# A change to a kernel

A Trainium2 kernel in raw Bass. Each change is traced through the code before it is run; then its result is given, and at the end why.

## The inputs

From the reference program:

~~~python
kernel_name = 'mk_recurrent_d2_jaxref_r8_6fe09d'
~~~

The reference program's inputs, by name, type and shape:

~~~text
L0_attn_x: float32 [2, 512, 256]
L0_attn_norm_scale: float32 [256]
L0_attn_in_proj_w: float32 [256, 1284]
L0_attn_conv_weight: float32 [4, 512]
L0_attn_conv_bias: float32 [512]
L0_attn_A_log: float32 [4]
L0_attn_dt_bias: float32 [4]
L0_attn_D: float32 [512]
L0_attn_out_proj_w: float32 [512, 256]
L0_ffn_gate_w: float32 [8, 256]
L0_ffn_fc1_w: float32 [8, 704, 256]
L0_ffn_fc2_w: float32 [8, 704, 256]
L0_ffn_proj_w: float32 [8, 256, 704]
L1_attn_Wq: float32 [2048, 256]
L1_attn_Wk: float32 [512, 256]
L1_attn_Wv: float32 [512, 256]
L1_attn_Wo: float32 [256, 2048]
L1_ffn_gamma: float32 [256]
L1_ffn_beta: float32 [256]
L1_ffn_weight: float32 [256, 256]
L1_ffn_bias: float32 [256]
L1_ffn_alpha: float32 [256]
~~~

## The kernel

This version passes the check below. Parts that the changes do not touch are left out, as marked.

~~~python
import concourse.bass as bass
from concourse import mybir
from contextlib import ExitStack
F32 = mybir.dt.float32
F32R = mybir.dt.float32r
BF16 = mybir.dt.bfloat16
U32 = mybir.dt.uint32
P = 128
BATCH, SEQ, C = 2, 512, 256
T = BATCH * SEQ
NT = T // P
TB = SEQ // P
KC = C // P
HALF = SEQ
DI, NH = 512, 4
NCH = DI // P
PROJ = 2 * DI + NH + 2 * P
DT0 = 2 * DI
B0, C0 = DT0 + NH, DT0 + NH + P
TAPS = 4
E, I = 8, 704
FULL = I // P
TAIL = I - FULL * P
NTAIL = E * TAIL // P
WM = 3 * C
FC2, PJ = C, 2 * C
H, KVH, HD = 32, 8, 64
GQ = H // KVH
GW = GQ * HD + 2 * HD
NR = GQ + 1
PAIRS = BATCH * GQ // 2
NCOL = P * TB * (TB + 1) // 2
PARAMS = {}
# ... lines 34 to 38 left out
NPARAM = _at
NCONST = 3 * P + E
NCOMB = E + NTAIL
MASKED = -1e30
PROJS = [("ssm", m) for m in range(NCH)] + [("B", 0), ("C", 0)] + [("gate", m) for m in range(NCH)]
POFF = [P * j * (j + 1) // 2 for j in range(TB)]
SCORES = [[(0, 3, 0)], [(0, 2, 0), (0, 0, 3 * P)], [(0, 1, 0), (1, 1, 2 * P)], [(1, 3, 0)], [(1, 2, 0), (1, 0, 3 * P)]]
MASKS = [(3 * P, 3 * P), (2 * P, 2 * P), (P, 0), (3 * P, 3 * P), (2 * P, 2 * P)]
HEADS_AT = (3, 5)
TURNED = [[(0, 0, 0)], [(0, 1, 0), (0, 3, 3 * P)], [(1, 0, 0)], [(1, 1, 0), (1, 3, 3 * P)], [(0, 2, 0), (1, 2, 2 * P)]]
STEPS = 5 * PAIRS
LAG = 6
TO_V = 2
def schedule(last, this, prep_last, prep):
    ready = [(0, 1, "VQ", 0, 0)]
    for t in range(NT):
        n = 2 * t + STEPS - 2 * NT + 1
        ready += [(n, 8, "Q", t, 0), (n + 2, 8.2, "R", t, 0), (n + 5, 6.5, "X", t, 0), (n + 6, 6.5, "X", t, 1)]
    own = [(13, 0, "VO", 0, 0)]
    for r in range(PAIRS):
        for k in range(5):
            n = 5 * r + k
            own += [(n, 2, "S", r, k), (n, 4, "E", r, k), (n + LAG, 3, "T", r, k), (n + LAG + TO_V, 5, "A", r, k)]
        for h in range(2):
            own += [(5 * r + HEADS_AT[h], 5, "N", r, h)]
        own += [(5 * r + 4 + LAG + TO_V + 1, 1, "O", r, 0)]
    for b in range(BATCH):
        for m in range(KC):
            own += [(5 * (2 * b + 1) + 4 + LAG + TO_V + 3 + 2 * m, 8.5, "W", b * KC + m, 0)]
    picked = [(n - late * STEPS, p, late, op, i, k)
              for at, late, wanted in ((own, True, last), (ready, True, prep_last), (own, False, this), (ready, False, prep))
              for n, p, op, i, k in at if wanted and (n >= STEPS) == late]
    return [z[2:] for z in sorted(picked, key=lambda z: z[:2])]
PREP = []
for _late, _op, _i, _k in schedule(False, False, False, True):
    PREP += [(_op, _i, _k)] + ([("F", _i, 0)] if _op == "Q" and _i < 6 else [])
TAKEN_EARLY = sum(z[0] == "X" for z in PREP)
LATE_W = sum(z[1] == "W" for z in schedule(True, False, False, False))
def layered_kernel(nc, x, params, consts, select, rope, w_in, w_out, w_moe, w_moe_tail, w_qkv, w_o, w_sign, out):
    ALU = mybir.AluOpType
    ACT = mybir.ActivationFunctionType
    AX = mybir.AxisListType
    ctx = ExitStack()
    with ctx:
        def sem(name):
            return ctx.enter_context(nc.semaphore(name))
        def sb(name, shape, dt=F32, scope=ctx):
            return scope.enter_context(nc.sbuf_tensor(name, shape, dt))
        bank = [ctx.enter_context(nc.psum_tensor(f"bank{i}", [P, HALF], F32)) for i in range(8)]
        cst = sb("cst", [P, NCONST])
        ident, upto, after = cst[:, 0:P], cst[:, P:2 * P], cst[:, 2 * P:3 * P]
# ... lines 90 to 100 left out
        def col(name, i=0):
            return par[:, PARAMS[name][0] + i:PARAMS[name][0] + i + 1]
        def cols(name):
            return par[:, PARAMS[name][0]:PARAMS[name][0] + PARAMS[name][1]]
# ... lines 105 to 130 left out
        BT = sb("BT", [P, T], F32, s1)
        CT = sb("CT", [P, T], F32, s1)
# ... lines 133 to 168 left out
        s3 = ExitStack()
        prob = sb("prob", [P, 2, 2, NCOL], F32, s3)
        before = prob[:, :, :, :].rearrange("p s h n -> p (s h n)")
# ... lines 172 to 189 left out
        id_r = sb("id_r", [P, P], F32R, s3)
        rot = sb("rot", [P, 2, NR, HD], F32, s3)
        qkr = sb("qkr", [P, 2, NR, HD], F32, s3)
        qk_hl = sb("qk_hl", [P, 2, NR + 1, 2, HD], F32R, s3)
        qT = sb("qT", [P, 2, GQ, T], F32R, s3)
        kT = sb("kT", [P, 2, 2, T], F32R, s3)
        v_hi = sb("v_hi", [P, 2, NT, 3 * HD], F32R, s3)
        v_lo = sb("v_lo", [P, 2, NT, 3 * HD], F32R, s3)
        nmax = sb("nmax", [P, 2, 2, TB], F32, s3)
        rsum = sb("rsum", [P, 2, 2, TB], F32, s3)
        rinv = sb("rinv", [P, 2, 2, TB], F32, s3)
        p_hi = sb("p_hi", [P, 4, HALF], F32R, s3)
        p_lo = sb("p_lo", [P, 4, HALF], F32R, s3)
        o_hi = sb("o_hi", [P, 2, 2, HALF], F32R, s3)
        o_lo = sb("o_lo", [P, 2, 2, HALF], F32R, s3)
        s3.close()
        def sems(names):
            return (sem(n) for n in names.split())
        x_in = [sem(f"x_in{b}") for b in range(BATCH)]
        par_in, cst_in, w_in_in, w_out_in, sel_in, wsg_in, rope_in, qkv_in, wo_in, out_done = sems(
# ... lines 210 to 229 left out
        wcen_ready, wsign_ready, wsT_full, wsT_ready, sign_ready, sign_full, ab_ready, g1_ready, mask_ready, vpad_ready = sems(
            "wcen_ready wsign_ready wsT_full wsT_ready sign_ready sign_full ab_ready g1_ready mask_ready vpad_ready")
        qkvhi_done, qkvlo_done, wohi_done, wolo_done, qkv_full, v_hi_done, b6_free, turned, rope_done = sems(
            "qkvhi_done qkvlo_done wohi_done wolo_done qkv_full v_hi_done b6_free turned rope_done")
        qkhi_done, qklo_done, tq_full, tq_taken = sems("qkhi_done qklo_done tq_full tq_taken")
        score_full, max_ready, exp_done, rinv_ready, prob_ready, pt_full, phi_done, plo_done, av_done = sems(
            "score_full max_ready exp_done rinv_ready prob_ready pt_full phi_done plo_done av_done")
        ohi_done, olo_done, wo_full = sems("ohi_done olo_done wo_full")
        ends = {}
        def end_phase(eng):
            k = ends[eng.engine] = ends.get(eng.engine, 0) + 1
            eng.drain().then_inc(phase_done, 1)
            eng.wait_ge(phase_done, 5 * k)
        def stepper(eng, signal):
            n = [0]
            def then(ins):
                n[0] += 1
                ins.then_inc(signal, 1)
                eng.wait_ge(signal, n[0])
            return then
        vec = nc.vector
        TT, TS, STT = vec.tensor_tensor, vec.tensor_scalar, vec.scalar_tensor_tensor
        pool = nc.gpsimd
        mm = nc.tensor.matmul
        block = ctx.enter_context(nc.Block())
        def carried(c):
            return c - c // TB
# ... lines 257 to 293 left out
        def _(dve):
            then = stepper(dve, vstep)
            def norm_stats(src, ready=None):
                for t in range(NT):
                    if ready:
                        ready(t)
                    ins = vec.bn_stats(stats[:, t, :], src[:, t, :])
                    ins.then_inc(stat_ready, 1)
                dve.wait_ge(stat_ready, NT * norms[0] + NT)
                for t in range(NT):
                    ins = vec.bn_aggr(mv[:, t, :], stats[:, t, :])
                    ins.then_inc(aggr_ready, 1)
                dve.wait_ge(aggr_ready, NT * norms[0] + NT)
                norms[0] += 1
            norms = [0]
            roots = [0]
            def rsqrt_asked(src, eps):
                TS(root_arg, src, eps, None, ALU.add).then_inc(var_ready, 1)
            def rsqrt_made(dst):
                roots[0] += 1
                dve.wait_ge(root_ready, roots[0])
                then(vec.reciprocal(dst, root))
                then(TT(sv[:, 3, :], root_arg, dst, ALU.mult))
                then(TT(sv[:, 3, :], sv[:, 3, :], dst, ALU.mult))
                then(TS(sv[:, 3, :], sv[:, 3, :], -0.5, 1.5, ALU.mult, ALU.add))
                then(TT(dst, dst, sv[:, 3, :], ALU.mult))
            def rsqrt(dst, src, eps):
                rsqrt_asked(src, eps)
                rsqrt_made(dst)
# ... lines 323 to 332 left out
            for src, scale, ready in ((h_tok, sv[:, 7, :], h_ready), (xn_tok, rstd, xn_ready)):
                for t in range(NT):
                    TS(src[:, t, :], x_tok[:, t, :], mv[:, t, 0:1], scale[:, t:t + 1], ALU.subtract, ALU.mult).then_inc(ready, 1)
            for k in range(KC * BATCH):
                b, c = k // KC, k % KC
# ... lines 338 to 381 left out
            def weigh_experts():
                dve.wait_ge(e2_ready, 1)
                then(TS(pr[:, 2, :], pr[:, 1, :], 1.0, None, ALU.add))
                then(vec.reciprocal(pr[:, 3, :], pr[:, 2, :]))
                then(TT(pr[:, 4, :], pr[:, 1, :], pr[:, 3, :], ALU.mult))
                for k in range(2):
                    then(TT(onehot[:, :, k, :], onehot[:, :, k, :],
                            pr[:, 3 + k, :].unsqueeze(2).to_broadcast([P, NT, E]), ALU.mult))
                then(TT(cmb[:, :, :], onehot[:, :, 0, :], onehot[:, :, 1, :], ALU.add))
                then(vec.tensor_copy(cmb_h[:, :, :], cmb[:, :, :]))
                then(vec.tensor_copy(cmb_hl[:, :, 0:E], cmb_h[:, :, :].bitcast(F32)))
                TT(cmb_hl[:, :, E:2 * E], cmb[:, :, :], cmb_h[:, :, :].bitcast(F32), ALU.subtract).then_inc(comb_ready, 1)
# ... lines 394 to 412 left out
            def lower_y(c):
                ts = slice(c * P, (c + 1) * P)
                dve.wait_ge(y_hi_done, c + 1)
                TT(y_lo[:, :, ts], gate[:, :, ts], y_hi[:, :, ts].bitcast(F32), ALU.subtract).then_inc(y_lo_done, 1)
            def residual(b):
                cs = slice(b * HALF, (b + 1) * HALF)
                for m in range(KC):
                    dve.wait_ge(s_full, b * KC + m + 1)
                    TT(sT[:, m, cs], bank[6 * (1 - b) + m][:, :], xnT[:, m, cs], ALU.add).then_inc(s_part, 1)
            def scan_front(c):
# ... lines 423 to 432 left out
                xt = bank[3][:, :].rearrange("p (h q) -> p h q", h=NH)
                TT(x_dt[:, c % 2, :, :], xt, dt[:, c, :].unsqueeze(2).to_broadcast([P, NH, P]), ALU.mult).then_inc(xdt_ready, 1)
                TT(x_end[:, c % 2, :, :], xt, w_end[:, c % 2, :].unsqueeze(2).to_broadcast([P, NH, P]), ALU.mult).then_inc(xend_ready, 1)
            def scan_back(c):
                ts = slice(c * P, (c + 1) * P)
# ... lines 438 to 442 left out
                if c % TB:
                    TT(state[:, :, :], state[:, :, :], added, ALU.add).then_inc(state_ready, 1)
                else:
                    vec.tensor_copy(state[:, :, :], added).then_inc(state_ready, 1)
# ... lines 447 to 466 left out
            def expert(e, chunks):
                for i in range(chunks):
                    for s in range(2):
                        u = e * (2 * FULL) + (2 * i + s)
                        dve.wait_ge(ab_full, u + 1)
                        dve.wait_ge(weighted, u + 1)
                        TT(act_h[:, s, :], act_c[:, s, :], bank[2 + s][:, :], ALU.mult).then_inc(h_made, 1)
                        dve.wait_ge(hhi_done, u + 1)
                        TT(h_lo[:, s, :], act_h[:, s, :], h_hi[:, s, :].bitcast(F32), ALU.subtract).then_inc(hlo_done, 1)
            with dve.Fori(0, E) as e:
                expert(e, FULL)
# ... lines 478 to 483 left out
            for n in range(NT // 2):
                dve.wait_ge(back_full, n + 1)
                xt2 = x_tok[:, 2 * n:2 * n + 2, :]
                TT(xt2, xt2, bank[n][:, :].rearrange("p (t c) -> p t c", c=C), ALU.add).then_inc(x_ready, 1)
            end_phase(dve)
            norm_stats(x_tok)
            rsqrt(rstd, mv[:, :, 1], 1e-5)
            for t in range(NT):
                TS(xn1[:, t, :], x_tok[:, t, :], mv[:, t, 0:1], rstd[:, t:t + 1], ALU.subtract, ALU.mult).then_inc(xn_ready, 1)
            for k in range(KC * BATCH):
                b, c = k // KC, k % KC
                cs = slice(b * HALF, (b + 1) * HALF)
                dve.wait_ge(hi_done, 2 * KC * BATCH + k + 1)
                TT(xnT_lo[:, c, cs], bank[k][:, :], xnT_hi[:, c, cs].bitcast(F32), ALU.subtract).then_inc(lo_done, 1)
            def gating(part):
                if part == 0:
                    dve.wait_ge(xn_ready, 2 * NT)
                    norm_stats(xn1)
                    rsqrt_asked(mv[:, :, 1], 1e-5)
                elif part == 1:
                    rsqrt_made(rrms)
                    for t in range(NT):
                        TS(xn2[:, t, :], xn1[:, t, :], mv[:, t, 0:1], rrms[:, t:t + 1], ALU.subtract, ALU.mult).then_inc(h_ready, 1)
                elif part == 2:
                    dve.wait_ge(wsg_in, 16)
                    then(vec.reduce_sum(wst[:, :, 0:1], wsg[:, :, :], axis=AX.X))
                    then(TS(wst[:, :, 1:2], wst[:, :, 0:1], 1.0 / C, None, ALU.mult))
                    for m in range(KC):
                        TS(wcen[:, m, :], wsg[:, m, :], wst[:, m, 1:2], None, ALU.subtract).then_inc(wcen_ready, 1)
                    TT(ab[:, :], cols("alpha"), cols("bias"), ALU.mult).then_inc(ab_ready, 1)
            def prep_v(g, a, t, qk_bank):
                tt = g * NT + t
                sl, hd2 = t % 2, HD // 2
                cosv = rp[:, t % TB, 0, :].unsqueeze(1).to_broadcast([P, NR, HD])
                sinv = rp[:, t % TB, 1, :].unsqueeze(1).to_broadcast([P, NR, HD])
                qk = qk_bank[:, 0:NR * HD].rearrange("p (h d) -> p h d", d=HD)
                dve.wait_ge(v_hi_done, tt + 1)
                if not isinstance(tt, int) or tt > 1:
                    dve.wait_ge(qklo_done, tt - 1)
                TT(qkr[:, sl, :, :], qk, cosv, ALU.mult)
                TT(rot[:, sl, :, 0:hd2], qk[:, :, hd2:HD], sinv[:, :, 0:hd2], ALU.mult)
                TT(rot[:, sl, :, hd2:HD], qk[:, :, 0:hd2], sinv[:, :, hd2:HD], ALU.mult).then_inc(turned, 1)
                TT(v_lo[:, a, t, HD:2 * HD], qk_bank[:, NR * HD:GW], v_hi[:, a, t, HD:2 * HD].bitcast(F32),
                   ALU.subtract).then_inc(b6_free, 1)
            def attend(now, now_set, steps):
                for late, op, i, k in steps:
                    g, a = (now - 1, 1 - now_set) if late else (now, now_set)
                    q = g * PAIRS + i
                    u = q * 5 + k
                    if op == "S":
                        bk = bank[(i + k) % 2]
                        dve.wait_ge(score_full, u + 1)
                        segs = SCORES[k]
                        if k == 2:
                            vec.tensor_reduce(out=nmax[:, i % 2, :, 1:2], in_=bk[:, :].rearrange("p (h n) -> p h n", h=2),
                                              op=ALU.max, axis=AX.X, negate=True).then_inc(max_ready, 1)
                        else:
                            for h, j, at in segs:
                                ins = vec.tensor_reduce(out=nmax[:, i % 2, h, j:j + 1], in_=bk[:, at:at + (j + 1) * P],
                                                        op=ALU.max, axis=AX.X, negate=True)
                            ins.then_inc(max_ready, 1)
                    elif op == "N":
                        dve.wait_ge(exp_done, q * 5 + (HEADS_AT[k] + 2))
                        vec.reciprocal(rinv[:, i % 2, k, :], rsum[:, i % 2, k, :]).then_inc(rinv_ready, 1)
                    elif op == "T":
                        b_ = (i + k) % 4
                        dve.wait_ge(phi_done, u + 1)
                        TT(p_lo[:, b_, :], bank[2 + b_ % 2][:, :], p_hi[:, b_, :].bitcast(F32), ALU.subtract).then_inc(plo_done, 1)
                    elif op == "O":
                        b, m = i // 2, i % 2
                        dve.wait_ge(ohi_done, q + 1)
                        TT(o_lo[:, b, m, :], bank[4 + m][:, :], o_hi[:, b, m, :].bitcast(F32), ALU.subtract).then_inc(olo_done, 1)
                    elif op == "W":
                        b, m = i // KC, i % KC
                        cs = slice(b * HALF, (b + 1) * HALF)
                        dve.wait_ge(wo_full, g * (BATCH * KC) + (i + 2))
                        TT(sT[:, m, cs], sT[:, m, cs], bank[6][:, :], ALU.add).then_inc(b6_free, 1)
                    elif op == "Q":
                        prep_v(g + 1, 1 - a, i, bank[6])
            dve.wait_ge(rope_in, 16)
            for op, i, k in PREP:
                if op == "Q":
                    prep_v(0, 0, i, bank[i % 3])
                elif op == "F":
                    gating(i)
            dve.wait_ge(vpad_ready, 5)
            attend(0, 0, schedule(False, True, True, True))
            with dve.Fori(0, KVH // 2 - 1) as gp:
                for a in range(2):
                    attend(gp * 2 + (1 + a), 1 - a, schedule(True, True, True, True))
            attend(KVH - 1, 1, schedule(True, True, True, False))
            attend(KVH, 0, schedule(True, False, False, False))
# ... lines 576 to 581 left out
            for n in range(NT // 2):
                dve.wait_ge(back_full, NT // 2 + n + 1)
                xt2 = x_tok[:, 2 * n:2 * n + 2, :]
                TT(xt2, xt2, bank[n][:, :].rearrange("p (t c) -> p t c", c=C), ALU.add).then_inc(x_ready, 1)
        @block.scalar
        def _(act):
            actv = nc.scalar.activation
            def root(n):
                act.wait_ge(var_ready, n + 1)
                actv(sv[:, 2, :], sv[:, 0, :], ACT.Sqrt).then_inc(root_ready, 1)
# ... lines 592 to 634 left out
            def upper_y(c):
                ts = slice(c * P, (c + 1) * P)
                act.wait_ge(y_ready, c + 1)
                actv(y_hi[:, :, ts], gate[:, :, ts], ACT.Copy).then_inc(y_hi_done, 1)
# ... lines 639 to 668 left out
            def split_hi(slot, n, arrived):
                act.wait_ge(slot_in[slot], arrived)
                act.wait_ge(hslot_free, n * 2 + 2)
                actv(w_hi[:, slot, :], wraw[:, slot, :], ACT.Copy).then_inc(whi_done, 1)
# ... lines 673 to 678 left out
            def expert(e, chunks, tail_next):
                for i in range(chunks):
                    for s in range(2):
                        u = e * (2 * FULL) + (2 * i + s)
                        act.wait_ge(ab_full, u + 1)
                        actv(act_s[:, s, :], bank[s][:, :], ACT.Silu).then_inc(silu_done, 1)
                        if s == 0 and (i + 2 < chunks or tail_next):
                            j = i + 2
                            split_hi(j % FULL, e * FULL + j, (e + (1 + j // FULL)) * 16)
                        act.wait_ge(h_made, u + 1)
                        act.wait_ge(hslot_free, u + (2 * FULL - 1))
                        actv(h_hi[:, s, :], act_h[:, s, :], ACT.Copy).then_inc(hhi_done, 1)
# ... lines 691 to 710 left out
            def gating(part):
                if part == 0:
                    root(3)
                elif part == 2:
                    for m in range(KC):
                        act.wait_ge(wcen_ready, m + 1)
                        actv(wsg[:, m, :], wcen[:, m, :], ACT.Sign).then_inc(wsign_ready, 1)
                elif part == 3:
                    for k in range(KC * BATCH):
                        b, c = k // KC, k % KC
                        act.wait_ge(tr_full, 3 * KC * BATCH + k + 1)
                        actv(signT[:, c, b * HALF:(b + 1) * HALF], bank[4 + k % 3][:, :], ACT.Sign, scale=col("gamma", c),
                             bias=col("beta", c)).then_inc(sign_ready, 1)
                elif part == 4:
                    act.wait_ge(wsT_full, 1)
                    actv(wsT[:, :, :], bank[4 + KC * BATCH % 3][:, :].rearrange("p (k o) -> p k o", k=KC), ACT.Copy).then_inc(wsT_ready, 1)
                elif part == 5:
                    act.wait_ge(ab_ready, 1)
                    for n in range(KC * BATCH):
                        m, s = n // 2, n % 2
                        act.wait_ge(sign_full, n + 1)
                        actv(g1T[:, m, s * HALF:(s + 1) * HALF], bank[4 + (KC * BATCH + 1 + n) % 3][:, :], ACT.Silu,
                             scale=col("alpha", m), bias=ab[:, m:m + 1]).then_inc(g1_ready, 1)
            def weights_q(g):
                act.wait_ge(qkv_in, g * 16 + 16)
                if not isinstance(g, int) or g:
                    act.wait_ge(qkv_full, g * NT)
                actv(qkv_hi[:, :, :], qkv_raw[:, :, :], ACT.Copy).then_inc(qkvhi_done, 1)
            def prep_copy(g, a, t, qk_bank):
                tt = g * NT + t
                act.wait_ge(qkv_full, tt + 1)
                if t == 0 and not (isinstance(g, int) and g <= 1):
                    act.wait_ge(av_done, (g - 1) * STEPS + (4 - STEPS // 2))
                if t == TB and not (isinstance(g, int) and g <= 1):
                    act.wait_ge(av_done, (g - 1) * STEPS + 4)
                actv(v_hi[:, a, t, HD:2 * HD], qk_bank[:, NR * HD:GW], ACT.Copy).then_inc(v_hi_done, 1)
            def prep_hi(g, t):
                tt = g * NT + t
                act.wait_ge(rope_done, tt + 1)
                if not isinstance(tt, int) or tt > 1:
                    act.wait_ge(tq_full, tt * 2 - 2)
                actv(qk_hl[:, t % 2, 0:NR, 0, :], qkr[:, t % 2, :, :], ACT.Copy)
                actv(qk_hl[:, t % 2, NR, 0, :], qkr[:, t % 2, GQ, :], ACT.Copy).then_inc(qkhi_done, 1)
            def prep_take(g, a, t, k, turn_bank):
                tt = g * NT + t
                act.wait_ge(tq_full, tt * 2 + (1 + k))
                dst = qT[:, a, :, t * P:(t + 1) * P] if k == 0 else kT[:, a, :, t * P:(t + 1) * P]
                n = GQ if k == 0 else 2
                actv(dst, turn_bank[:, 0:n * P].rearrange("p (h n) -> p h n", n=P), ACT.Copy,
                     scale=1.0 if k == 0 else HD ** -0.5).then_inc(tq_taken, 1)
            def attend(now, now_set, steps):
                for late, op, i, k in steps:
                    g, a = (now - 1, 1 - now_set) if late else (now, now_set)
                    q = g * PAIRS + i
                    u = q * 5 + k
                    if op == "E":
                        bk = bank[(i + k) % 2]
                        act.wait_ge(max_ready, u + 1)
                        if k == 0 and (not isinstance(g, int) or q > 1):
                            act.wait_ge(pt_full, q * 5 - 5)
                        for h, j, at in SCORES[k]:
                            ins = actv(prob[:, i % 2, h, POFF[j]:POFF[j] + (j + 1) * P], bk[:, at:at + (j + 1) * P], ACT.Exp,
                                       bias=nmax[:, i % 2, h, j:j + 1], accum_out=rsum[:, i % 2, h, j:j + 1])
                        ins.then_inc(exp_done, 1)
                    elif op == "T":
                        b_ = (i + k) % 4
                        act.wait_ge(pt_full, u + 1)
                        act.wait_ge(av_done, u + 1)
                        actv(p_hi[:, b_, :], bank[2 + b_ % 2][:, :], ACT.Copy).then_inc(phi_done, 1)
                    elif op == "O":
                        b, m = i // 2, i % 2
                        act.wait_ge(av_done, q * 5 + 9)
                        if m == 0 and not (isinstance(g, int) and b * KC + g * (BATCH * KC) <= 1):
                            act.wait_ge(wo_full, g * (BATCH * KC) + (b * KC - 1))
                        actv(o_hi[:, b, m, :], bank[4 + m][:, :], ACT.Copy).then_inc(ohi_done, 1)
                    elif op == "VO":
                        act.wait_ge(wo_in, g * 16 + 16)
                        act.wait_ge(wo_full, g * (BATCH * KC) + 1)
                        actv(wo_hi[:, :, :], wo_raw[:, :, :], ACT.Copy).then_inc(wohi_done, 1)
                    elif op == "VQ":
                        weights_q(g + 1)
                    elif op == "Q":
                        prep_copy(g + 1, 1 - a, i, bank[6])
                    elif op == "R":
                        prep_hi(g + 1, i)
                    elif op == "X":
                        prep_take(g + 1, 1 - a, i, k, bank[7])
            act.sem_inc(exp_done, 2)
            act.wait_ge(vpad_ready, 4)
            for op, i, k in PREP:
                if op == "Q":
                    prep_copy(0, 0, i, bank[i % 3])
                elif op == "R":
                    prep_hi(0, i)
                elif op == "X":
# ... lines 806 to 815 left out
        def _(gp_):
            GT = pool.tensor_tensor
            gp_.wait_ge(w_in_hi_done, 1)
            GT(w_in_lo[:, :, :], w_in_sb[:, :, :], w_in_hi[:, :, :].bitcast(F32), ALU.subtract).then_inc(w_in_ready, 1)
            gp_.wait_ge(w_out_hi_done, 1)
            GT(w_out_lo[:, :, :], w_out_sb[:, :, :], w_out_hi[:, :, :].bitcast(F32), ALU.subtract).then_inc(w_out_ready, 1)
            def first_tap(b):
                for m in range(NCH):
                    gp_.wait_ge(ssm_in, b * NCH + m + 1)
                    pool.tensor_scalar(xs[:, m, b * HALF:(b + 1) * HALF], ssm[:, m, TAPS - 1:TAPS - 1 + SEQ],
                                       col("conv_w", m * TAPS + TAPS - 1), col("conv_b", m), ALU.mult, ALU.add).then_inc(conv_start, 1)
            for b in range(BATCH):
                first_tap(b)
            gp_.wait_ge(dt_ready, 1)
            def decay(c):
                if c > 1:
                    gp_.wait_ge(decay_full, c - 1)
                GT(decay_in[:, c % 2, :, :], upto.unsqueeze(1).to_broadcast([P, NH, P]),
                   dts[:, 7, c, :].unsqueeze(2).to_broadcast([P, NH, P]), ALU.mult).then_inc(decay_ready, 1)
            decay(0)
            for c in range(NT):
                ts = slice(c * P, (c + 1) * P)
                if c + 1 < NT:
                    decay(c + 1)
                gp_.wait_ge(exps_ready, c + 1)
                gp_.wait_ge(cbm_ready, c + 1)
                if c > 1:
                    gp_.wait_ge(y_full, c - 1)
                GT(mix[:, c % 2, :, :], within[:, c % 2, :, :], cbm[:, c % 2, :].unsqueeze(1).to_broadcast([P, NH, P]),
                   ALU.mult).then_inc(mix_ready, 1)
# ... lines 846 to 849 left out
            def split_lo(slot, n):
                gp_.wait_ge(whi_done, n + 1)
                GT(w_lo[:, slot, :], wraw[:, slot, :], w_hi[:, slot, :].bitcast(F32), ALU.subtract).then_inc(wlo_done, 1)
            split_lo(0, 0)
            split_lo(1, 1)
            gp_.wait_ge(spread_a, NCOMB)
            gp_.wait_ge(spread_v, NCOMB)
            def expert(e, chunks, tail_next):
                for i in range(chunks):
                    which = bass.ds(e, 1) if chunks == FULL else slice(E + i, E + i + 1)
                    for s in range(2):
                        u = e * (2 * FULL) + (2 * i + s)
                        gp_.wait_ge(silu_done, u + 1)
                        gp_.sem_inc(silu_seen, 1)
                        GT(act_c[:, s, :], act_s[:, s, :], comb[:, which, s * HALF:(s + 1) * HALF].rearrange("p a n -> p (a n)"),
                           ALU.mult).then_inc(weighted, 1)
                        if s == 0 and (i + 2 < chunks or tail_next):
                            split_lo((i + 2) % FULL, e * FULL + (i + 2))
            with gp_.Fori(0, E) as e:
                expert(e, FULL, True)
            expert(E, NTAIL, False)
            end_phase(gp_)
            pool.memset(v_hi[:, :, :, 0:HD].bitcast(F32), 0.0).then_inc(vpad_ready, 1)
            pool.memset(v_hi[:, :, :, 2 * HD:3 * HD].bitcast(F32), 0.0).then_inc(vpad_ready, 1)
            pool.memset(v_lo[:, :, :, 2 * HD:3 * HD].bitcast(F32), 0.0).then_inc(vpad_ready, 1)
            pool.memset(v_lo[:, :, :, 0:HD].bitcast(F32), 0.0).then_inc(vpad_ready, 1)
            pool.memset(sT[:, :, :], 0.0).then_inc(vpad_ready, 1)
            def weights_q(g):
                gp_.wait_ge(qkvhi_done, g + 1)
                GT(qkv_lo[:, :, :], qkv_raw[:, :, :], qkv_hi[:, :, :].bitcast(F32), ALU.subtract).then_inc(qkvlo_done, 1)
            def prep_rope(g, t):
                tt = g * NT + t
                gp_.wait_ge(turned, tt + 1)
                GT(qkr[:, t % 2, :, :], qkr[:, t % 2, :, :], rot[:, t % 2, :, :], ALU.add).then_inc(rope_done, 1)
            def prep_lo(g, t):
                tt = g * NT + t
                gp_.wait_ge(qkhi_done, tt + 1)
                GT(qk_hl[:, t % 2, 0:NR, 1, :], qkr[:, t % 2, :, :], qk_hl[:, t % 2, 0:NR, 0, :].bitcast(F32),
                   ALU.subtract).then_inc(qklo_done, 1)
            def attend(now, now_set, steps):
                for late, op, i, k in steps:
                    g, a = (now - 1, 1 - now_set) if late else (now, now_set)
                    q = g * PAIRS + i
                    if op == "N":
                        gp_.wait_ge(rinv_ready, q * 2 + (k + 1))
                        for j in range(TB):
                            seg = prob[:, i % 2, k, POFF[j]:POFF[j] + (j + 1) * P]
                            ins = GT(seg, seg, rinv[:, i % 2, k, j:j + 1].to_broadcast([P, (j + 1) * P]), ALU.mult)
                        ins.then_inc(prob_ready, 1)
                    elif op == "VO":
                        gp_.wait_ge(wohi_done, g + 1)
                        GT(wo_lo[:, :, :], wo_raw[:, :, :], wo_hi[:, :, :].bitcast(F32), ALU.subtract).then_inc(wolo_done, 1)
                    elif op == "VQ":
                        weights_q(g + 1)
                    elif op == "Q":
                        prep_rope(g + 1, i)
                    elif op == "R":
                        prep_lo(g + 1, i)
# ... lines 908 to 920 left out
        def _(pe):
            def tr(dst, src):
                return nc.tensor.transpose(dst, src, ident)
            def split3(dst, w_h, w_l, m_h, m_l, start, stop):
                mm(dst, w_l, m_h, start=start, stop=False)
                mm(dst, w_h, m_l, start=False, stop=False)
                return mm(dst, w_h, m_h, start=False, stop=stop)
# ... lines 928 to 971 left out
            def out_product(b):
                cs = slice(b * HALF, (b + 1) * HALF)
                pe.wait_ge(w_out_ready, 1)
                pe.wait_ge(y_lo_done, (b + 1) * TB)
                for m in range(KC):
                    for k in range(NCH):
                        ins = split3(bank[6 * (1 - b) + m][:, :], w_out_hi[:, k, m * P:(m + 1) * P], w_out_lo[:, k, m * P:(m + 1) * P],
                                     y_hi[:, k, cs], y_lo[:, k, cs], k == 0, k == NCH - 1)
                    ins.then_inc(s_full, 1)
# ... lines 981 to 983 left out
            def scan_front(c):
# ... lines 985 to 991 left out
                mm(bank[0][:, :], after, dec, start=True, stop=True)
                mm(bank[1][:, :], ones[:, :], dec, start=True, stop=True).then_inc(decay_full, 1)
                if c:
                    pe.wait_ge(cbm_ready, c)
                mm(bank[2][:, 0:P], BT[:, ts], CT[:, ts], start=True, stop=True).then_inc(cb_full, 1)
                pe.wait_ge(xs_ready, (c // TB + 1) * NCH)
                if c:
# ... lines 999 to 1046 left out
            def in_products(slot, s):
                cs = slice(s * HALF, (s + 1) * HALF)
                for bk, at in ((bank[s], 0), (bank[2 + s], FC2)):
                    for c in range(KC):
                        w = slice(at + c * P, at + (c + 1) * P)
                        ins = split3(bk[:, :], w_hi[:, slot, w], w_lo[:, slot, w], xnT_hi[:, c, cs], xnT_lo[:, c, cs],
                                     c == 0, c == KC - 1)
                ins.then_inc(ab_full, 1)
# ... lines 1055 to 1057 left out
            def expert(e, chunks, tail_next):
                for i in range(chunks):
                    for s in range(2):
                        u = e * (2 * FULL) + (2 * i + s)
                        if i + 1 < chunks or tail_next:
                            if s == 0:
                                pe.wait_ge(wlo_done, e * FULL + (i + 2))
                            pe.wait_ge(h_made, u + 1)
                            in_products((i + 1) % FULL, s)
                        pe.wait_ge(hlo_done, u + 1)
                        last = chunks == NTAIL and i == chunks - 1
                        for m in range(KC):
                            w = slice(PJ + m * P, PJ + (m + 1) * P)
                            ins = split3(bank[4 + 2 * m + s][:, :], w_hi[:, i, w], w_lo[:, i, w], h_hi[:, s, :], h_lo[:, s, :], False, last)
                        ins.then_inc(hslot_free, 1)
# ... lines 1073 to 1082 left out
            def turn_norm(k, src, ready, bk):
                b, c = k // KC, k % KC
                pe.wait_ge(ready, NT + (b + 1) * TB)
                for t in range(TB):
                    ins = tr(bk[:, t * P:(t + 1) * P], src[:, b * TB + t, c * P:(c + 1) * P])
                ins.then_inc(tr_full, 1)
# ... lines 1089 to 1091 left out
            def gating(part):
                if part == 3:
                    for k in range(KC * BATCH):
                        if k >= 3:
                            pe.wait_ge(sign_ready, k - 2)
                        turn_norm(k, xn2, h_ready, bank[4 + k % 3])
                elif part == 4:
                    pe.wait_ge(wsign_ready, KC)
                    pe.wait_ge(sign_ready, KC * BATCH - 2)
                    for k in range(KC):
                        for m in range(KC):
                            ins = tr(bank[4 + KC * BATCH % 3][:, (k * KC + m) * P:(k * KC + m + 1) * P], wsg[:, m, k * P:(k + 1) * P])
                    ins.then_inc(wsT_full, 1)
                elif part == 5:
                    pe.wait_ge(wsT_ready, 1)
                    pe.wait_ge(sign_ready, KC * BATCH)
                    for n in range(KC * BATCH):
                        m, s = n // 2, n % 2
                        if n >= 3:
                            pe.wait_ge(g1_ready, n - 2)
                        for c in range(KC):
                            ins = mm(bank[4 + (KC * BATCH + 1 + n) % 3][:, :], wsT[:, c, m * P:(m + 1) * P],
                                     signT[:, c, s * HALF:(s + 1) * HALF], start=c == 0, stop=c == KC - 1)
                        ins.then_inc(sign_full, 1)
            def prep_qkv(g, t, event, qk_bank):
                if t == 0:
                    pe.wait_ge(qkvlo_done, g + 1)
                if not isinstance(event, int) or event > 0:
                    pe.wait_ge(b6_free, event)
                for c in range(KC):
                    ts = slice(t * P, (t + 1) * P)
                    ins = split3(qk_bank[:, 0:GW], xnT_hi[:, c, ts], xnT_lo[:, c, ts], qkv_hi[:, c, :], qkv_lo[:, c, :],
                                 c == 0, c == KC - 1)
                ins.then_inc(qkv_full, 1)
            def prep_turn(g, t, k, ahead, turn_bank):
                tt = g * NT + t
                if k == 0:
                    pe.wait_ge(qklo_done, tt + 1)
                if not isinstance(tt, int) or tt * 2 + k > ahead:
                    pe.wait_ge(tq_taken, tt * 2 + (k - ahead))
                flat = qk_hl[:, t % 2, :, :, :].rearrange("p h a d -> p (h a d)")
                for j in range(GQ if k == 0 else 2):
                    at = j * P if k == 0 else GQ * P + j * HD
                    ins = mm(turn_bank[:, j * P:(j + 1) * P], flat[:, at:at + P], id_r[:, :], start=True, stop=True)
                ins.then_inc(tq_full, 1)
            def attend(now, now_set, steps):
# ... lines 1138 to 1142 left out
                for late, op, i, k in steps:
# ... lines 1144 to 1160 left out
                    elif op == "T":
                        if k in (0, 2):
                            pe.wait_ge(prob_ready, q * 2 + (1 if k == 0 else 2))
                        pe.wait_ge(plo_done, u + 1)
                        for h, j, at in TURNED[k]:
                            for r in range(j, TB):
                                ins = tr(bank[2 + (i + k) % 2][:, at + (r - j) * P:at + (r - j + 1) * P],
                                         prob[:, i % 2, h, POFF[r] + j * P:POFF[r] + (j + 1) * P])
                        ins.then_inc(pt_full, 1)
                    elif op == "A":
                        pe.wait_ge(plo_done, u + 3)
                        if k == 0:
                            pe.wait_ge(olo_done, q + 1)
                        b_ = (i + k) % 4
                        for h, j, at in TURNED[k]:
                            n = (TB - j) * P
                            dst = bank[4 + i % 2][:, j * P:j * P + n]
                            vs = slice(HD, 3 * HD) if h == 0 else slice(0, 2 * HD)
                            last = k == 4 and h == 1
                            ins = split3(dst, v_hi[:, a, b * TB + j, vs], v_lo[:, a, b * TB + j, vs], p_hi[:, b_, at:at + n],
                                         p_lo[:, b_, at:at + n], k == 0, last)
                        ins.then_inc(av_done, 1)
                    elif op == "W":
                        m = i % KC
                        b = i // KC
                        pe.wait_ge(wolo_done, g + 1)
                        pe.wait_ge(olo_done, g * PAIRS + (2 * b + 4))
                        pe.wait_ge(b6_free, event + done6)
                        done6 += 1
                        for c in range(2):
                            ins = split3(bank[6][:, :], wo_hi[:, c, m * P:(m + 1) * P], wo_lo[:, c, m * P:(m + 1) * P],
                                         o_hi[:, b, c, :], o_lo[:, b, c, :], c == 0, c == 1)
                        ins.then_inc(wo_full, 1)
                    elif op == "Q":
                        prep_qkv(g + 1, i, event + done6, bank[6])
                        done6 += 1
                    elif op == "X":
                        prep_turn(g + 1, i, k, 0, bank[7])
            pe.sem_inc(plo_done, 2)
            pe.sem_inc(olo_done, 2)
            pe.sem_inc(av_done, 4)
            pe.sem_inc(wo_full, 1)
            pe.wait_ge(mask_ready, 3)
            for op, i, k in PREP:
                if op == "Q":
                    prep_qkv(0, i, i - 2, bank[i % 3])
# ... lines 1207 to 1230 left out
    after = p[:, None] > p[None, :]
# ... lines 1232 to 1245 left out
def kernel(**inputs):
# ... lines 1247 to 1250 left out
    def by_column(v):
        return v.reshape(-1, P).T
    def rows(v):
        return np.broadcast_to(v, (P, v.shape[0]))
# ... lines 1255 to 1264 left out
    def chunks(f, n):
        return f.reshape(n, P, KC, P).transpose(0, 3, 2, 1).reshape(n, P, C)
# ... lines 1267 to 1282 left out
    args = [nc.dram_tensor(k, v.shape, mybir.dt.from_np(v.dtype), kind="ExternalInput").ap() for k, v in sent.items()]
    args.append(nc.dram_tensor("out_x", (T, C), F32, kind="ExternalOutput").ap())
# ... lines 1285 to 1288 left out
~~~

## The check

Each version is built for the chip and then run in the instruction-level simulator with its race detector on. The run must end, and the outputs must be finite and agree with the reference within bounds. A version can fail by a data race, a semaphore race, a deadlock, NaN or inf, wrong values, a read of memory that it has not written, or a refusal by the build. The simulator fills memory that was never written with NaN and refuses most reads of bytes that still belong to an earlier tile.

## Change 1, to the kernel above

~~~diff
--- before.py
+++ after.py
@@ -45,7 +45,7 @@
 SCORES = [[(0, 3, 0)], [(0, 2, 0), (0, 0, 3 * P)], [(0, 1, 0), (1, 1, 2 * P)], [(1, 3, 0)], [(1, 2, 0), (1, 0, 3 * P)]]
 MASKS = [(3 * P, 3 * P), (2 * P, 2 * P), (P, 0), (3 * P, 3 * P), (2 * P, 2 * P)]
 HEADS_AT = (3, 5)
-TURNED = [[(0, 0, 0)], [(0, 1, 0), (0, 3, 3 * P)], [(1, 0, 0)], [(1, 1, 0), (1, 3, 3 * P)], [(0, 2, 0), (1, 2, 2 * P)]]
+TURNED = [[(0, 0, 0)], [(0, 1, 0), (0, 3, 3 * P)], [(0, 2, 0), (1, 2, 2 * P)], [(1, 0, 0)], [(1, 1, 0), (1, 3, 3 * P)]]
 STEPS = 5 * PAIRS
 LAG = 6
 TO_V = 2
@@ -61,10 +61,11 @@
             own += [(n, 2, "S", r, k), (n, 4, "E", r, k), (n + LAG, 3, "T", r, k), (n + LAG + TO_V, 5, "A", r, k)]
         for h in range(2):
             own += [(5 * r + HEADS_AT[h], 5, "N", r, h)]
-        own += [(5 * r + 4 + LAG + TO_V + 1, 1, "O", r, 0)]
+        own += [(5 * r + 2 + LAG + TO_V + 1, 1, "O", r, 0), (5 * r + 4 + LAG + TO_V + 1, 1, "O", r, 1)]
+        own += [(5 * r + 4 + LAG + TO_V + 2, 1, "H", r, 0)]
     for b in range(BATCH):
         for m in range(KC):
-            own += [(5 * (2 * b + 1) + 4 + LAG + TO_V + 3 + 2 * m, 8.5, "W", b * KC + m, 0)]
+            own += [(5 * (2 * b + 1) + 4 + LAG + TO_V + 4 + 2 * m, 8.5, "W", b * KC + m, 0)]
     picked = [(n - late * STEPS, p, late, op, i, k)
               for at, late, wanted in ((own, True, last), (ready, True, prep_last), (own, False, this), (ready, False, prep))
               for n, p, op, i, k in at if wanted and (n >= STEPS) == late]
@@ -193,13 +194,14 @@
         qk_hl = sb("qk_hl", [P, 2, NR + 1, 2, HD], F32R, s3)
         qT = sb("qT", [P, 2, GQ, T], F32R, s3)
         kT = sb("kT", [P, 2, 2, T], F32R, s3)
-        v_hi = sb("v_hi", [P, 2, NT, 3 * HD], F32R, s3)
-        v_lo = sb("v_lo", [P, 2, NT, 3 * HD], F32R, s3)
+        v_hl = sb("v_hl", [P, 2, NT, 3, HD], F32R, s3)
         nmax = sb("nmax", [P, 2, 2, TB], F32, s3)
         rsum = sb("rsum", [P, 2, 2, TB], F32, s3)
         rinv = sb("rinv", [P, 2, 2, TB], F32, s3)
         p_hi = sb("p_hi", [P, 4, HALF], F32R, s3)
         p_lo = sb("p_lo", [P, 4, HALF], F32R, s3)
+        half = sb("half", [P, HALF], F32, s3)
+        o_sum = sb("o_sum", [P, 2, HALF], F32, s3)
         o_hi = sb("o_hi", [P, 2, 2, HALF], F32R, s3)
         o_lo = sb("o_lo", [P, 2, 2, HALF], F32R, s3)
         s3.close()
@@ -234,7 +236,7 @@
         qkhi_done, qklo_done, tq_full, tq_taken = sems("qkhi_done qklo_done tq_full tq_taken")
         score_full, max_ready, exp_done, rinv_ready, prob_ready, pt_full, phi_done, plo_done, av_done = sems(
             "score_full max_ready exp_done rinv_ready prob_ready pt_full phi_done plo_done av_done")
-        ohi_done, olo_done, wo_full = sems("ohi_done olo_done wo_full")
+        half_done, osum_done, ohi_done, olo_done, wo_full = sems("half_done osum_done ohi_done olo_done wo_full")
         ends = {}
         def end_phase(eng):
             k = ends[eng.engine] = ends.get(eng.engine, 0) + 1
@@ -523,7 +525,7 @@
                 TT(qkr[:, sl, :, :], qk, cosv, ALU.mult)
                 TT(rot[:, sl, :, 0:hd2], qk[:, :, hd2:HD], sinv[:, :, 0:hd2], ALU.mult)
                 TT(rot[:, sl, :, hd2:HD], qk[:, :, 0:hd2], sinv[:, :, hd2:HD], ALU.mult).then_inc(turned, 1)
-                TT(v_lo[:, a, t, HD:2 * HD], qk_bank[:, NR * HD:GW], v_hi[:, a, t, HD:2 * HD].bitcast(F32),
+                TT(v_hl[:, a, t, 1, :], qk_bank[:, NR * HD:GW], v_hl[:, a, t, 0, :].bitcast(F32),
                    ALU.subtract).then_inc(b6_free, 1)
             def attend(now, now_set, steps):
                 for late, op, i, k in steps:
@@ -550,9 +552,11 @@
                         dve.wait_ge(phi_done, u + 1)
                         TT(p_lo[:, b_, :], bank[2 + b_ % 2][:, :], p_hi[:, b_, :].bitcast(F32), ALU.subtract).then_inc(plo_done, 1)
                     elif op == "O":
-                        b, m = i // 2, i % 2
-                        dve.wait_ge(ohi_done, q + 1)
-                        TT(o_lo[:, b, m, :], bank[4 + m][:, :], o_hi[:, b, m, :].bitcast(F32), ALU.subtract).then_inc(olo_done, 1)
+                        hs = slice(k * HD, (k + 1) * HD)
+                        if k == 0 and (not isinstance(g, int) or q > 1):
+                            dve.wait_ge(olo_done, q - 1)
+                        dve.wait_ge(half_done, q * 2 + (k + 1))
+                        TT(o_sum[hs, i % 2, :], bank[4 + k][hs, :], half[hs, :], ALU.add).then_inc(osum_done, 1)
                     elif op == "W":
                         b, m = i // KC, i % KC
                         cs = slice(b * HALF, (b + 1) * HALF)
@@ -566,7 +570,7 @@
                     prep_v(0, 0, i, bank[i % 3])
                 elif op == "F":
                     gating(i)
-            dve.wait_ge(vpad_ready, 5)
+            dve.wait_ge(vpad_ready, 1)
             attend(0, 0, schedule(False, True, True, True))
             with dve.Fori(0, KVH // 2 - 1) as gp:
                 for a in range(2):
@@ -743,7 +747,8 @@
                     act.wait_ge(av_done, (g - 1) * STEPS + (4 - STEPS // 2))
                 if t == TB and not (isinstance(g, int) and g <= 1):
                     act.wait_ge(av_done, (g - 1) * STEPS + 4)
-                actv(v_hi[:, a, t, HD:2 * HD], qk_bank[:, NR * HD:GW], ACT.Copy).then_inc(v_hi_done, 1)
+                actv(v_hl[:, a, t, 0:3:2, :], qk_bank[:, NR * HD:GW].unsqueeze(1).to_broadcast([P, 2, HD]),
+                     ACT.Copy).then_inc(v_hi_done, 1)
             def prep_hi(g, t):
                 tt = g * NT + t
                 act.wait_ge(rope_done, tt + 1)
@@ -778,11 +783,14 @@
                         act.wait_ge(av_done, u + 1)
                         actv(p_hi[:, b_, :], bank[2 + b_ % 2][:, :], ACT.Copy).then_inc(phi_done, 1)
                     elif op == "O":
+                        act.wait_ge(av_done, q * 5 + (7 + 2 * k))
+                        actv(half[k * HD:(k + 1) * HD, :], bank[4 + k][(1 - k) * HD:(2 - k) * HD, :], ACT.Copy).then_inc(half_done, 1)
+                    elif op == "H":
                         b, m = i // 2, i % 2
-                        act.wait_ge(av_done, q * 5 + 9)
+                        act.wait_ge(osum_done, q * 2 + 4)
                         if m == 0 and not (isinstance(g, int) and b * KC + g * (BATCH * KC) <= 1):
                             act.wait_ge(wo_full, g * (BATCH * KC) + (b * KC - 1))
-                        actv(o_hi[:, b, m, :], bank[4 + m][:, :], ACT.Copy).then_inc(ohi_done, 1)
+                        actv(o_hi[:, b, m, :], o_sum[:, m, :], ACT.Copy).then_inc(ohi_done, 1)
                     elif op == "VO":
                         act.wait_ge(wo_in, g * 16 + 16)
                         act.wait_ge(wo_full, g * (BATCH * KC) + 1)
@@ -796,7 +804,6 @@
                     elif op == "X":
                         prep_take(g + 1, 1 - a, i, k, bank[7])
             act.sem_inc(exp_done, 2)
-            act.wait_ge(vpad_ready, 4)
             for op, i, k in PREP:
                 if op == "Q":
                     prep_copy(0, 0, i, bank[i % 3])
@@ -869,10 +876,6 @@
                 expert(e, FULL, True)
             expert(E, NTAIL, False)
             end_phase(gp_)
-            pool.memset(v_hi[:, :, :, 0:HD].bitcast(F32), 0.0).then_inc(vpad_ready, 1)
-            pool.memset(v_hi[:, :, :, 2 * HD:3 * HD].bitcast(F32), 0.0).then_inc(vpad_ready, 1)
-            pool.memset(v_lo[:, :, :, 2 * HD:3 * HD].bitcast(F32), 0.0).then_inc(vpad_ready, 1)
-            pool.memset(v_lo[:, :, :, 0:HD].bitcast(F32), 0.0).then_inc(vpad_ready, 1)
             pool.memset(sT[:, :, :], 0.0).then_inc(vpad_ready, 1)
             def weights_q(g):
                 gp_.wait_ge(qkvhi_done, g + 1)
@@ -896,6 +899,10 @@
                             seg = prob[:, i % 2, k, POFF[j]:POFF[j] + (j + 1) * P]
                             ins = GT(seg, seg, rinv[:, i % 2, k, j:j + 1].to_broadcast([P, (j + 1) * P]), ALU.mult)
                         ins.then_inc(prob_ready, 1)
+                    elif op == "H":
+                        gp_.wait_ge(ohi_done, q + 1)
+                        GT(o_lo[:, i // 2, i % 2, :], o_sum[:, i % 2, :], o_hi[:, i // 2, i % 2, :].bitcast(F32),
+                           ALU.subtract).then_inc(olo_done, 1)
                     elif op == "VO":
                         gp_.wait_ge(wohi_done, g + 1)
                         GT(wo_lo[:, :, :], wo_raw[:, :, :], wo_hi[:, :, :].bitcast(F32), ALU.subtract).then_inc(wolo_done, 1)
@@ -1169,22 +1176,22 @@
                         ins.then_inc(pt_full, 1)
                     elif op == "A":
                         pe.wait_ge(plo_done, u + 3)
-                        if k == 0:
-                            pe.wait_ge(olo_done, q + 1)
+                        if k in (0, 2):
+                            pe.wait_ge(osum_done, q * 2 + (1 + k // 2))
                         b_ = (i + k) % 4
                         for h, j, at in TURNED[k]:
                             n = (TB - j) * P
-                            dst = bank[4 + i % 2][:, j * P:j * P + n]
-                            vs = slice(HD, 3 * HD) if h == 0 else slice(0, 2 * HD)
-                            last = k == 4 and h == 1
-                            ins = split3(dst, v_hi[:, a, b * TB + j, vs], v_lo[:, a, b * TB + j, vs], p_hi[:, b_, at:at + n],
-                                         p_lo[:, b_, at:at + n], k == 0, last)
+                            dst = bank[4 + h][:, j * P:j * P + n]
+                            v = v_hl[:, a, b * TB + j, h:h + 2, :].rearrange("p z d -> p (z d)")
+                            first, last = (k, j) in ((0, 0), (2, 2)) and h == k // 2, (h, j) in ((0, 2), (1, 3))
+                            mm(dst, v, p_hi[:, b_, at:at + n], start=first, stop=False, skip_group_check=True)
+                            ins = mm(dst, v, p_lo[:, b_, at:at + n], start=False, stop=last, skip_group_check=True)
                         ins.then_inc(av_done, 1)
                     elif op == "W":
                         m = i % KC
                         b = i // KC
                         pe.wait_ge(wolo_done, g + 1)
-                        pe.wait_ge(olo_done, g * PAIRS + (2 * b + 4))
+                        pe.wait_ge(olo_done, g * PAIRS + (2 * b + 2))
                         pe.wait_ge(b6_free, event + done6)
                         done6 += 1
                         for c in range(2):
@@ -1197,7 +1204,7 @@
                     elif op == "X":
                         prep_turn(g + 1, i, k, 0, bank[7])
             pe.sem_inc(plo_done, 2)
-            pe.sem_inc(olo_done, 2)
+            pe.sem_inc(osum_done, 2)
             pe.sem_inc(av_done, 4)
             pe.sem_inc(wo_full, 1)
             pe.wait_ge(mask_ready, 3)
~~~

### Trace

**1. Hunks.**
- TURNED: head 1's first block now shares k=2 with head 0's last.
- schedule: "O" per head at 5r+11 and 5r+13, new "H" at 5r+14, and "W" one step later.
- Buffers: v_hi/v_lo become v_hl (three blocks); half and o_sum are added.
- Semaphores: half_done and osum_done are added.
- DVE prep_v writes v_hl block 1. DVE "O" adds bank[4+k] and half into o_sum. The vpad_ready wait drops 5→1.
- ACT prep_copy writes blocks 0 and 2. "O" copies half a bank. "H" makes o_hi. A vpad wait goes.
- Pool: four memsets go; "H" makes o_lo.
- PE "A": bank 4+h, two matmuls, new start/stop, osum_done waits. "W" waits olo_done at 2b+2. The sem_inc(…,2) moves from olo_done to osum_done.

**2. TURNED against prob_ready.** PE "T" waits `q * 2 + (1 if k == 0 else 2)` at k 0 and 2. Head 1 first appears at k=2, as (1,2), so it is covered. Every (h,j), 2×4 pairs, appears once.

**3. Arithmetic of "A".** For h=0, v is blocks 0:2 = (hi, lo). Partitions 0..63 of bank 4 get v_hi·p and 64..127 get v_lo·p. For h=1, v is blocks 1:3 = (lo, hi), so bank 5 has hi on 64..127. ACT copies rows (1-k)*64 to (2-k)*64 into half rows k*64, and DVE adds rows hs of bank 4+k. Both heads land on their old partitions. Correct.

**4. Start bits.** Bank 4: j=0 starts over all 512 columns, then j=1, 3, 2 add. Bank 5: is a start covering only columns 256..511 enough? `(2,2)` with h==1 starts there. The Trainium skill's PSUM page says first_mm clears the bits of the whole 2 KiB bank and that a later matmul overwrites where a bit is clear. So (1,0) overwrites columns 0..255 and adds on 256..511. Its p_lo matmul then adds everywhere. Right values. Segment (0,2) at k=2 has h=0, so it does not restart.

**5. Reuse of banks 4 and 5.** PE k=0 waits osum_done 2q+1; less the seed of 2, that is 2q-1 real, so O(q-1,0) is done. k=2 waits for 2q real, O(q-1,1). ACT's reads precede DVE's through half_done. ACT "O" k=0 waits av_done 5q+7; less the seed of 4, A(q,0..2) are done, and k=2 is where head 0 ends. k=1 gives 5q+5 real. Matches.

**6. half and o_sum.** half rows 0..63 for q+1 are written after A(q+1,2), which follows A(q+1,0), which waited for O(q,0). Rows 64..127 follow through the k=2 wait on O(q,1). o_sum slot i%2 waits olo_done q-1, so H(q-2) on Pool has finished, and Pool itself followed ACT's ohi_done. Ordered.

**7. o_hi and o_lo.** ACT "H" waits osum_done 2q+4, 2q+2 real. m==0 waits wo_full 4g+2b-1, the earlier group's W pair for that b. PE "W" waits olo_done 4g+2b+2 without a seed: pairs 2b and 2b+1. All agree.

**8. Padding and space.** The three v_hl blocks are all written: 0 and 2 by ACT, 1 by DVE after v_hi_done. There is no unwritten block, and the removed memsets take their waits with them. sT's memset is now increment 1, matching DVE's wait. v shrinks from 24576 to 12288 bytes while half and o_sum add 6144, so space falls. Pool "H" touches SBUF only. ACT's source is PSUM with a broadcast read; its destination is 4-byte SBUF.

**9. Schedule positions of "W".** n = 5(2b+1)+4+6+2+4+2m. b=0: 21, 23. b=1: 31, 33. STEPS=20, so all are late, at steps 1, 3, 11, 13 of the next attend. Before the change they were at 0, 2, 10, 12. "Q" sits at 2t+5: 5, 7, 9, 11, 13, 15, 17, 19, priority 8. "VO" stays at `(13, 0, "VO", 0, 0)`. Formerly the last W (12) preceded VO (13). Now W(i=3) is (13, 8.5), VO is (13, 0), and Q(t=4) is (13, 8). Does that order still close?

**10. ACT at step 13 of attend(now=1).** VO has g=1: `act.wait_ge(wo_full, g * (BATCH * KC) + 1)` = 5. With PE's seed of 1, four real W are needed: W(0,0) to W(0,3). The fourth is the one now at step 13. ACT's later entries of that step (O, T, E, X, Q, R) sit behind this wait in its stream.

**11. PE at step 13.** Printed S, T and A entries come before priority 8. T (u offset 7) waits plo_done u+1, real u-1, met by earlier steps. A (offset 5) needs real plo_done u+1, produced at step 11. O(r,1) at 5r+13 with r=0 is ACT and DVE work only. Then Q(t=4) runs: its b6_free event is W's at step 11, whose DVE add needs only wo_full. It issues and increments qkv_full.
Next is W(0,3): `pe.wait_ge(b6_free, event + done6)`. done6 was just raised by Q(t=4), so this wait counts one more release than Q's own did: Q(t=4)'s release of bank 6. The initial value of event is in left-out lines, but the increments of done6 in both branches are printed, and a single bank 6 must be released before each use.

**12. Who releases it.** DVE "Q" calls prep_v for group 2, t=4. It has `dve.wait_ge(v_hi_done, tt + 1)` ahead of the b6_free increment. v_hi_done for that tile comes from ACT's prep_copy at (13, 8), behind VO at (13, 0). So ACT VO waits for wo_full from PE W(0,3), PE W waits for b6_free from DVE prep_v, DVE waits for v_hi_done from ACT Q, and ACT Q is behind VO. The cycle is closed.

**13. Is there another source?** wo_full is raised only by W and by the seed of 1. v_hi_done is raised only by prep_copy, and counts for t=4 require that very call. b6_free is raised only by prep_v and DVE "W"; DVE's W(0,3) waits for `i + 2` = 5 on wo_full, the same missing count. Nothing breaks the cycle. attend(0) escapes, since it has no late W and VO with g=0 needs only 1.

**14. Weighing.** The dataflow of the new halves, banks and buffers closes everywhere examined. No race or value fault appears before attend(1). Left-out parts of attend hold S and event setup and cannot supply the missing v_hi_done. The forecast is a certain hang in the first trip of the Fori, at step 13, on every timing.

Verdict before the run: it deadlocks (chance of passing: 4 in 100).

### Result

The version deadlocked.

~~~text
DeadlockException: Deadlock detected!
simulate(): machine quiescent with 20 timeline(s) still parked — deadlock:
  Core 0: DVE waits for ACT, ACT waits for PE, PE waits for DVE.
  The program has branches, so an instruction said to be still to come may never run.
  Core 0: DVE is stuck at I-1252 (TensorTensor, kernel.py:559): half_done (Sem227) is 9 and 
~~~

## Trying a fix

Steps 9 to 13 found this cycle. DVE's half_done of 9 covers O up to q=4, k=0; by the code O(4,1) needs 10, the cut-off target. ACT's O is at (13, 1), behind VO, so DVE stops even before the prep_v that PE's W needs.

~~~diff
--- before.py
+++ after.py
@@ -55,5 +55,5 @@
         n = 2 * t + STEPS - 2 * NT + 1
         ready += [(n, 8, "Q", t, 0), (n + 2, 8.2, "R", t, 0), (n + 5, 6.5, "X", t, 0), (n + 6, 6.5, "X", t, 1)]
-    own = [(13, 0, "VO", 0, 0)]
+    own = [(14, 0, "VO", 0, 0)]
     for r in range(PAIRS):
         for k in range(5):
~~~

At step 14, VO follows ACT's O and Q of step 13. DVE's O and prep_v can then finish, b6_free frees W(0,3), and wo_full reaches VO's count. The new weights are first read at step 1 of the next attend. No count or buffer changes. The remaining risk is a fault in the new halves or in left-out lines, hidden so far because only the first trip had begun. Chance of passing: 88 in 100.

The patched version passed the check.

The run confirms that with VO at 14 the program ends with correct values; it was not run on a chip. The patch cures the cycle by placing VO after the last late W, and keeps all of change 1. It gives up one step between VO and the first W that reads the new weights, at step 1 of the next attend. That PE's W needs this `prep_v` rests on left-out lines, where `event` starts.

## Why change 1 failed

The rule comes from the code: each engine runs its steps in list order, and a wait that is not met blocks all that follows. The run hangs when what a wait counts needs, directly or through other engines, an entry behind that wait. If every entry comes after whatever its waits count, in the one order that all engines share, no such cycle can form.

In the passing kernel the last late W was n = 32, step 12, one step before VO at 13. That single step protected the wait. A chip would hang too by the same waits (not run).

The trace in hindsight. Steps 9 to 11 decided it: W now shares step 13 with VO, and VO needs `wo_full` 5. One edge is false as an account of where the engines stop. Step 12 says "DVE waits for v_hi_done from ACT Q". DVE never reaches that Q at (13, 8); it parks at O, (13, 1). Step 11 had set this O aside as "ACT and DVE work only", though step 10 had put O behind VO on ACT. The `v_hi_done` wait would also have blocked, so the forecast stands. The result bears out `attend(1)`, as 9 is 4·2+1. Step 11 rested on left-out lines for S and for the start of `event`.

To carry over. When entries of a step table shared by several engines are moved, compare each moved entry with those left in place that wait for it, priorities within the step included. Then walk each engine's list in that step to the first wait that cannot be met.
